# A change to a kernel

A Trainium2 kernel in Tile. Each change is traced through the code before it is run; then its result is given, and at the end why.

## The inputs

From the reference program:

~~~python
kernel_name = 'mk_flamingo_gated_d1_seqx_r2_1afa08'
~~~

The reference program's inputs, by name, type and shape:

~~~text
x: float32 [4, 2048, 512]
ctx_1024: float32 [4, 77, 512]
g_xattn: float32 [1]
g_ffn: float32 [1]
L0_xattn_ln_gamma: float32 [512]
L0_xattn_ln_beta: float32 [512]
L0_xattn_w_q: float32 [512, 1024]
L0_xattn_w_kv: float32 [512, 2048]
L0_xattn_w_out: float32 [1024, 512]
L0_xattn_b_out: float32 [512]
L0_xattn_gate: float32 [1]
L0_ffn_gate_w: float32 [10, 512]
L0_ffn_gate_b: float32 [10]
L0_ffn_expert_w: float32 [8, 512, 512]
L0_ffn_expert_b: float32 [8, 512]
~~~

## The kernel

This version passes the check below. Parts that the changes do not touch are left out, as marked.

~~~python
from contextlib import ExitStack
import concourse.bass as bass
import concourse.tile as tile
from concourse import mybir
from concourse.masks import make_identity
from concourse._compat import with_exitstack
F32 = mybir.dt.float32
BF16 = mybir.dt.bfloat16
I32 = mybir.dt.int32
U32 = mybir.dt.uint32
AF = mybir.ActivationFunctionType
ALU = mybir.AluOpType
AX = mybir.AxisListType
PSUM = bass.MemoryType.PSUM
ENG = mybir.EngineType
P = 128
# ... lines 17 to 19 left out
def kernel_body(
    ctx: ExitStack,
    tc: tile.TileContext,
    x: bass.AP,
    ctx_in: bass.AP,
    g_xattn: bass.AP,
    g_ffn: bass.AP,
    ln_gamma: bass.AP,
    ln_beta: bass.AP,
    w_q: bass.AP,
    w_kv: bass.AP,
    w_out: bass.AP,
    b_out: bass.AP,
    gate: bass.AP,
    gate_w: bass.AP,
    gate_b: bass.AP,
    expert_w: bass.AP,
    expert_b: bass.AP,
    out: bass.AP,
):
    nc = tc.nc
    B, S, D = x.shape
    SK = ctx_in.shape[1]
    INNER = w_q.shape[1]
    DH = 64
    H = INNER // DH
    NPAIR = H // 2
    NC = D // P
    NE = expert_w.shape[0]
    NG = gate_w.shape[0]
    assert NPAIR * P == INNER and NPAIR == 8
    W2 = 2 * SK
    COLS = H * SK
    NKC = -(-(COLS + 1) // P)
    KLAST = COLS + 1 - (NKC - 1) * P
    PADC = NKC * P
    TPB = S // P
    NT = B * TPB
    T = NT * P
    SCALE = DH ** -0.5
    ROW = 528
    NRB = 9
# ... lines 62 to 68 stand in the diff
    oft = of.rearrange("(t p) d -> t p d", p=P)
    const = ctx.enter_context(tc.tile_pool(name="const", bufs=1))
# ... lines 71 to 77 stand in the diff
        return ps_m.tile([P, 512], F32, tag="mm", name=name)
    ident = const.tile([P, P], F32, name="ident")
    make_identity(nc, ident)
    eps_t = const.tile([P, 1], F32, name="eps_t")
    nc.gpsimd.memset(eps_t, EPS)
    eps2_t = const.tile([P, 1], F32, name="eps2_t")
    nc.gpsimd.memset(eps2_t, EPS * EPS)
    ones_b = const.tile([P, P], BF16, name="ones_b")
    nc.gpsimd.memset(ones_b, 1.0)
    upper = const.tile([P, P], BF16, name="upper")
    nc.gpsimd.memset(upper, 1.0)
    nc.gpsimd.affine_select(
        upper, upper, pattern=[[1, P]], compare_op=ALU.is_gt, fill=0.0,
        base=0, channel_multiplier=-1,
    )
    iota_e = const.tile([P, NG], F32, name="iota_e")
    nc.gpsimd.iota(iota_e, [[1, NG]], base=0, channel_multiplier=0, allow_small_or_imprecise_dtypes=True)
    rowoff = const.tile([1, 2 * NG], BF16, name="rowoff")
    nc.gpsimd.memset(rowoff, float(BIG))
    for k in range(2):
        for e in range(NE):
            nc.gpsimd.memset(rowoff[:, k * NG + e : k * NG + e + 1], float(e * CAP))
    tokid = const.tile([P, NT], I32, name="tokid")
    nc.gpsimd.iota(tokid, [[P, NT]], base=0, channel_multiplier=1)
    onehot = const.tile([P, P], F32, name="onehot")
    nc.gpsimd.memset(onehot, 0.0)
    nc.gpsimd.memset(onehot[0:1, KLAST - 1 : KLAST], 1.0)
    attns = []
    for n in range(2):
        a = const.tile([P, COLS + 1], F32, name=f"attn{n}")
        nc.gpsimd.memset(a[:, COLS:], 1.0)
        attns.append(a)
    rows = []
    for n in range(NRB):
# ... lines 112 to 125 stand in the diff
    gbias = const.tile([P, NG], F32, name="gbias")
    bout = const.tile([P, D], F32, name="bout")
    nc.gpsimd.memset(bout, 0.0)
    gwb = const.tile([P, NG, D], F32, name="gwb")
    nc.gpsimd.dma_start(gam, ln_gamma.rearrange("(c p) -> p c", p=P))
    nc.gpsimd.dma_start(bet, ln_beta.rearrange("(c p) -> p c", p=P))
    for n, g in enumerate((g_xattn, gate, g_ffn)):
        nc.gpsimd.dma_start(gates[:, n : n + 1], g.partition_broadcast(P))
    nc.gpsimd.dma_start(gbias, gate_b.partition_broadcast(P))
    nc.gpsimd.dma_start(bout[0:1, :], b_out.unsqueeze(0))
    tg = const.tile([P, 3], F32, name="tg")
    nc.scalar.activation(tg, gates, AF.Tanh)
    gx = const.tile([P, 1], F32, name="gx")
    nc.vector.tensor_mul(gx, tg[:, 0:1], tg[:, 1:2])
    gf = tg[:, 2:3]
    big = const.tile([P, NE * NC * D], F32, name="big")
    we = big.rearrange("p (e c d) -> p e c d", e=NE, c=NC)
    o = 0
    wqT = big[:, o : o + NPAIR * D].rearrange("p (j d) -> p j d", j=NPAIR)
    o += NPAIR * D
    wout = big[:, o : o + NPAIR * D].rearrange("p (j d) -> p j d", j=NPAIR)
    o += NPAIR * D
    kT = big[:, o : o + NPAIR * B * SK].rearrange("p (j k) -> p j k", j=NPAIR)
    o += NPAIR * B * SK
    vT = big[:, o : o + NPAIR * B * SK].rearrange("p (j k) -> p j k", j=NPAIR)
    o += NPAIR * B * SK
    assert o <= NE * NC * D
    m_sb = const.tile([P, NC, COLS], F32, name="m_sb")
    vw = const.tile([P, NKC, D], F32, name="vw")
    with tc.tile_pool(name="setup", bufs=1) as sp, tc.tile_pool(name="wstream", bufs=4) as wsp:
        cn = sp.tile([SK, B, D], F32, name="cn")
        nc.sync.dma_start(cn, ctx_in.rearrange("b k d -> k b d"))
        cT = sp.tile([P, NC, B * SK], F32, name="cT")
        for c in range(NC):
            ptr = tr_tile(f"ctr{c}")
            for b in range(B):
                nc.tensor.transpose(
                    ptr[:, b, :SK], cn[:, b, c * P : (c + 1) * P], ident[:SK, :SK]
                )
            nc.vector.tensor_copy(
                cT[:, c, :].rearrange("p (b k) -> p b k", b=B), ptr[:, :, :SK]
            )
        for s in range(INNER // P):
            w = wsp.tile([P, NC, 2 * P], F32, tag="ws", name=f"wkv{s}")
# ... lines 170 to 172 left out
            for half in range(2):
                j = 2 * s + half
                pk = mm_tile(f"pkv{j}")
                for c in range(NC):
                    nc.tensor.matmul(
                        pk[:, : B * SK],
                        w[:, c, half * P : (half + 1) * P],
                        cT[:, c, :],
                        start=(c == 0),
                        stop=(c == NC - 1),
                    )
                dst = kT[:, j, :] if j < NPAIR else vT[:, j - NPAIR, :]
                if half:
                    nc.vector.tensor_copy(dst, pk[:, : B * SK])
                else:
                    nc.scalar.copy(dst, pk[:, : B * SK])
        for c in range(NC):
            w = wsp.tile([P, INNER], F32, tag="ws", name=f"wq{c}")
            nc.sync.dma_start(w, w_q[c * P : (c + 1) * P, :])
            for g in range(NPAIR // 4):
                ptr = tr_tile(f"qtr{c}_{g}")
                for jj in range(4):
                    j = 4 * g + jj
                    nc.tensor.transpose(ptr[:, jj, :], w[:, j * P : (j + 1) * P], ident)
                nc.vector.tensor_copy(
                    wqT[:, 4 * g : 4 * g + 4, c * P : (c + 1) * P], ptr
                )
        nc.sync.dma_start(wout, w_out.rearrange("(j p) n -> p j n", p=P))
    work = ctx.enter_context(tc.tile_pool(name="work", bufs=2))
    small = ctx.enter_context(tc.tile_pool(name="small", bufs=3))
    def fill_blk(v, b, src):
        for hh in range(2):
            r = slice(hh * DH, (hh + 1) * DH)
            nc.gpsimd.tensor_copy(
                v[r, :, hh * SK : (hh + 1) * SK], src[r, :, b * SK : (b + 1) * SK]
            )
    def build_m(b):
        for j0, j1 in ((0, 3), (3, 6), (6, 8)):
            for c in range(NC):
                pm = mm_tile(f"pm{b}_{c}_{j0}")
                for j in range(j0, j1):
                    nc.tensor.matmul(
                        pm[:, (j - j0) * W2 : (j - j0 + 1) * W2],
                        wqT[:, j, c * P : (c + 1) * P],
                        kblk[:, j, :],
                        start=True,
                        stop=True,
                    )
                nc.scalar.copy(m_sb[:, c, j0 * W2 : j1 * W2], pm[:, : (j1 - j0) * W2])
    def build_vw(b):
        for k in range(NKC):
            js = [j for j in range(NPAIR) if j * W2 < (k + 1) * P and (j + 1) * W2 > k * P]
            last = k == NKC - 1
            pv = mm_tile(f"pv{b}_{k}")
            for n, j in enumerate(js):
                a = j * GAP + P + k * P - j * W2
                nc.tensor.matmul(
                    pv,
                    vblk[:, a : a + P],
                    wout[:, j, :],
                    start=(n == 0),
                    stop=(n == len(js) - 1 and not last),
                )
# ... lines 236 to 242 stand in the diff
        nc.gpsimd.memset(t, 1.0)
        e12.append(t)
    def stile(tag, i, n=1, dt=F32):
        return small.tile([P, n], dt, tag=tag, name=f"{tag}_{i}")
    def load_x(i):
        xt = work.tile([P, D], F32, tag="x", name=f"x_{i}", bufs=5)
        nc.sync.dma_start(xt, xf[i])
        xs[i] = xt
    def norm_stats(key, src):
        st = stile("st" + key[0], key, 6)
        nc.vector.bn_stats(st, src)
        mv = stile("mv" + key[0], key, 2)
        nc.vector.bn_aggr(mv, st)
        mvs[key] = mv
    def norm_root(key):
        twice, mv = key[0] == "a", mvs[key]
        sd = stile("sd" + key[0], key)
        nc.scalar.activation(
            sd,
            mv[:, 1:2],
            AF.Sqrt,
            bias=eps2_t if twice else eps_t,
            scale=1.0 + EPS if twice else 1.0,
        )
        sds[key] = sd
    def norm_shift(key):
        mv, sd = mvs.pop(key), sds.pop(key)
        rs = stile("rs" + key[0], key)
        nc.vector.reciprocal(rs, sd)
        nb = stile("nb" + key[0], key)
        nc.vector.scalar_tensor_tensor(nb, mv[:, 0:1], -1.0, rs, ALU.mult, ALU.mult)
        norms[key] = rs, nb
    def norm_apply(key, dst, src):
        rs, nb = norms.pop(key)
        nc.scalar.activation(dst, src, AF.Identity, bias=nb, scale=rs)
    def input_transpose(i):
        y = ys.pop(i)
        ptr = tr_tile(f"xtr{i}")
        for c in range(NC):
            nc.tensor.transpose(ptr[:, c, :], y[:, c * P : (c + 1) * P], ident)
        xnT = work.tile([P, NC, P], F32, tag="xnT", name=f"xnT_{i}", bufs=2)
        for c in range(NC):
            nc.scalar.activation(
                xnT[:, c, :],
                ptr[:, c, :],
                AF.Identity,
                bias=bet[:, c : c + 1],
                scale=gam[:, c : c + 1],
            )
        xnTs[i] = xnT
    def heads(t):
# ... lines 294 to 300 stand in the diff
                scs[i][:, n0:n1],
                xnTs[i][:, c, :],
                m_sb[:, c, n0:n1],
                start=(c == 0),
                stop=(c == NC - 1),
            )
    def softmax_exp(i):
        s, a = heads(scs.pop(i)), heads(attns[i % 2])
        xnTs.pop(i)
        mx, nm, sm = (stile(t, i, H) for t in ("mx", "nmx", "sm"))
        nc.vector.tensor_reduce(mx, s, AX.X, ALU.max)
        nc.vector.tensor_scalar(nm, mx, -SCALE, None, ALU.mult)
        for h in range(H):
            nc.scalar.activation(
                a[:, h, :],
                s[:, h, :],
                AF.Exp,
                bias=nm[:, h : h + 1],
                scale=SCALE,
                accum_out=sm[:, h : h + 1],
            )
        smxs[i] = sm
    def softmax_div(i):
        a = heads(attns[i % 2])
        ri = stile("ri", i, H)
        nc.vector.reciprocal(ri, smxs.pop(i))
        nc.vector.tensor_tensor(
            a, a, ri.unsqueeze(2).to_broadcast([P, H, SK]), ALU.mult
        )
    def attn_transpose(i, g):
        attn = attns[i % 2]
        k0 = 4 * g
        n = min(4, NKC - k0)
        ptr = tr_tile(f"atr{i}_{g}")
        aT = work.tile([P, 4, P], F32, tag="aT", name=f"aT_{i}_{g}", bufs=3)
        for k in range(k0, k0 + n):
            m = KLAST if k == NKC - 1 else P
            nc.tensor.transpose(ptr[:m, k - k0, :], attn[:, k * P : k * P + m], ident)
        full = n if k0 + n < NKC else n - 1
        nc.scalar.copy(aT[:, :full, :], ptr[:, :full, :])
        if full < n:
            nc.scalar.copy(aT[:KLAST, full, :], ptr[:KLAST, full, :])
        aTs[i, g] = aT
    def attend(i):
        po = mm_tile(f"po{i}")
        for k in range(NKC):
            m = KLAST if k == NKC - 1 else P
            nc.tensor.matmul(
                po,
                aTs[i, k // 4][:m, k % 4, :],
                vw[:m, k, :],
                start=(k == 0),
                stop=(k == NKC - 1),
# ... lines 354 to 360 stand in the diff
    def gate_logits(i, e0, e1):
        if e0 == 0:
            pgs[i] = stile("pg", i, NG)
        for e in range(e0, e1):
            prod = work.tile([P, D], F32, tag="prod", name=f"prod_{i}_{e}", bufs=1)
            nc.vector.tensor_tensor_reduce(
                prod,
                hrs[i][:, :D],
                gwb[:, e, :],
                1.0,
                gbias[:, e : e + 1],
                ALU.mult,
                ALU.add,
                pgs[i][:, e : e + 1],
            )
    csum = [small.tile([P, 2, NG], BF16, tag="cs", name="cs_init")]
    nc.vector.memset(csum[0], 0.0)
    counted = {}
    def choose(i):
        pg = pgs.pop(i)
        v8, i8 = stile("v8", i, 8), stile("i8", i, 8, U32)
        nc.vector.max(v8, pg)
        nc.vector.max_index(i8, v8, pg)
        msk = small.tile([P, 2, NG], BF16, tag="msk", name=f"msk_{i}")
        nc.vector.tensor_tensor(
            msk,
            iota_e.unsqueeze(1).to_broadcast([P, 2, NG]),
            i8[:, 0:2].unsqueeze(2).to_broadcast([P, 2, NG]),
            ALU.is_equal,
        )
        c1 = small.tile([P, 2, NG], BF16, tag="cs", name=f"cs_{i}")
        nc.vector.tensor_tensor(c1, csum[0], msk, ALU.add)
        nc.scalar.activation(
            e12[i % 3][:, 1:2], v8[:, 0:1], AF.Exp, bias=v8[:, 1:2], scale=-1.0
        )
        nc.gpsimd.tensor_copy(hrs[i][:, D + 2 : D + 3].bitcast(I32), tokid[:, i : i + 1])
        i8s[i], msks[i], counted[i] = i8, msk, csum[0]
        csum[0] = c1
    def weigh(i):
        w2, dn, rd = stile("w2", i, 2), stile("dn", i), stile("rd", i)
        nc.vector.scalar_tensor_tensor(
            w2, i8s.pop(i)[:, 0:2], float(NE), e12[i % 3], ALU.is_lt, ALU.mult
        )
# ... lines 404 to 412 stand in the diff
        nc.tensor.matmul(
            pp[:, : 2 * NG],
            ones_b,
            counted.pop(i).rearrange("p k e -> p (k e)"),
# ... lines 417 to 422 stand in the diff
        )
        dst = small.tile([P, 2], I32, tag="dst", name=f"dst_{i}")
        with nc.allow_low_precision("row numbers are whole and below 2^24"):
            nc.vector.tensor_reduce(dst, pos, AX.X, ALU.add)
        for k in range(2):
            ins = nc.gpsimd.indirect_dma_start(
                out=hb[k],
                out_offset=bass.IndirectOffsetOnAxis(ap=dst[:, k : k + 1], axis=0),
                in_=hr[:, :].bitcast(I32),
                in_offset=None,
                bounds_check=NROWS - 1,
                oob_is_err=False,
# ... lines 435 to 440 stand in the diff
    def step(i):
        if is_tile(i + 4):
            load_x(i + 4)
        if is_tile(i + 1):
            if (i + 1) % TPB == 0:
                build_m((i + 1) // TPB)
            scores(i + 1, 0)
        if is_tile(i + 2):
            input_transpose(i + 2)
        for g in range(3):
            if is_tile(i):
                attn_transpose(i, g)
            if is_tile(i + 1) and g < 2:
                scores(i + 1, g + 1)
        if is_tile(i + 1):
            softmax_exp(i + 1)
        if is_tile(i):
            attend(i)
        if (i + 1) % TPB == 0 and is_tile(i + 1):
            build_vw((i + 1) // TPB)
        if is_tile(i - 1):
            gate_logits(i - 1, EARLY, NG)
            choose(i - 1)
        if is_tile(i + 4):
            norm_stats(f"a{i + 4}", xs[i + 4])
        if is_tile(i + 3):
            ys[i + 3] = work.tile([P, D], F32, tag="y", name=f"y_{i + 3}", bufs=2)
            norm_apply(f"a{i + 3}", ys[i + 3], xs[i + 3])
        if is_tile(i + 4):
            norm_root(f"a{i + 4}")
        if is_tile(i + 1):
            softmax_div(i + 1)
        if is_tile(i):
            residual(i)
            norm_stats(f"h{i}", x1s[i])
            norm_root(f"h{i}")
        if is_tile(i + 4):
# ... lines 478 to 483 stand in the diff
            hrs[i] = rows[i % NRB]
            norm_apply(f"h{i}", hrs[i][:, :D], x1s.pop(i))
            gate_logits(i, 0, EARLY)
        if (i + 2) % TPB == TPB // 2 and i + 2 < NT - TPB:
# ... lines 488 to 592 stand in the diff
            in_=of,
            in_offset=bass.IndirectOffsetOnAxis(ap=tok, axis=0),
            bounds_check=T - 1,
            oob_is_err=False,
        )
# ... lines 598 to 648 stand in the diff
            out_offset=bass.IndirectOffsetOnAxis(ap=tok, axis=0),
            in_=acc,
            in_offset=None,
            bounds_check=T - 1,
            oob_is_err=False,
        )
# ... lines 655 to 726 stand in the diff
    'L0_ffn_gate_w', 'L0_ffn_gate_b', 'L0_ffn_expert_w', 'L0_ffn_expert_b',
]
_OUTS = [((4, 2048, 512), 'float32')]
def kernel(**inputs):
    import numpy as _np
    import concourse.bacc as _bacc
    import concourse.tile as _tile
    from concourse import mybir as _mybir
    from concourse.bass_utils import run_bass_kernel_spmd as _run
    nc = _bacc.Bacc("TRN2", target_bir_lowering=False, num_devices=1)
    arrays, args = {}, []
    for name in _INS:
        a = _np.ascontiguousarray(inputs[name])
        arrays[f"in_{name}_dram"] = a
        args.append(nc.dram_tensor(f"in_{name}_dram", a.shape, _mybir.dt.from_np(a.dtype), kind="ExternalInput").ap())
    for i, (shape, dtype) in enumerate(_OUTS):
        dt = _mybir.dt.from_np(_np.dtype(dtype))
        args.append(nc.dram_tensor(f"out_{i}_dram", shape, dt, kind="ExternalOutput").ap())
    with _tile.TileContext(nc) as tc:
        kernel_body(tc, *args)
    r = _run(nc, [arrays], core_ids=[0])
    got = tuple(r.results[0][f"out_{i}_dram"] for i in range(len(_OUTS)))
    return got[0]
~~~

## The check

Each version is built for the chip and then run in the instruction-level simulator with its race detector on. The run must end, and the outputs must be finite and agree with the reference within bounds. A version can fail by a data race, a semaphore race, a deadlock, NaN or inf, wrong values, a read of memory that it has not written, or a refusal by the build. The simulator fills memory that was never written with NaN and refuses most reads of bytes that still belong to an earlier tile. Tile gives a tile its slot at its first write; tiles of one tag take their slots in the order in which the code first writes them, while other ready work may be reordered; a deadlock over slots is found when the kernel is built.

## Change 1, to the kernel above

~~~diff
--- before.py
+++ after.py
@@ -62,7 +62,11 @@
     CAP = T
     NROWS = NE * CAP
     BIG = 4 * NROWS
-    NS = NT + NE
+    N1 = 16
+    NA = NT - N1
+    EVER = NT - 13
+    SNAP = NT - 5
+    MAGIC = 1.5 * 2.0**30
     GAP = W2 + P
     xf = x.flatten_outer_dims().rearrange("(t p) d -> t p d", p=P)
     of = out.flatten_outer_dims()
@@ -71,7 +75,7 @@
     ps_s = ctx.enter_context(tc.tile_pool(name="ps_s", bufs=1, space=PSUM))
     ps_t = ctx.enter_context(tc.tile_pool(name="ps_t", bufs=2, space=PSUM))
     ps_m = ctx.enter_context(tc.tile_pool(name="ps_m", bufs=3, space=PSUM))
-    hb = [tc.dram_tile([NROWS + 1, ROW], I32, name=f"hb{k}") for k in range(2)]
+    hb = [tc.dram_tile([NROWS + P, ROW], I32, name=f"hb{k}") for k in range(2)]
     def tr_tile(name):
         return ps_t.tile([P, 4, P], F32, tag="tr", name=name)
     def mm_tile(name):
@@ -112,14 +116,16 @@
         r = const.tile([P, ROW], F32, name=f"row{n}")
         nc.gpsimd.memset(r[:, D:], 0.0)
         rows.append(r)
-    nc.gpsimd.memset(rows[0][0:1, :D], 0.0)
-    nc.gpsimd.memset(rows[0][0:1, D + 2 : D + 3].bitcast(I32), BIG)
+    nc.gpsimd.memset(rows[0][:, :D], 0.0)
+    nc.gpsimd.memset(rows[0][:, D + 2 : D + 3].bitcast(I32), BIG)
     for k in range(2):
-        nc.gpsimd.dma_start(hb[k][NROWS : NROWS + 1, :], rows[0][0:1, :].bitcast(I32))
-    kblk = const.tile([P, NPAIR, W2], F32, name="kblk")
-    vblk = const.tile([P, NPAIR * GAP + P], F32, name="vblk")
-    for blk in (kblk, vblk):
-        nc.gpsimd.memset(blk, 0.0)
+        nc.gpsimd.dma_start(hb[k][NROWS:, :], rows[0][:, :].bitcast(I32))
+    blks = const.tile([P, NE * D], F32, name="blks")
+    assert NPAIR * (W2 + GAP) + P <= NE * D
+    nc.gpsimd.memset(blks, 0.0)
+    kblk = blks[:, : NPAIR * W2].rearrange("p (j k) -> p j k", j=NPAIR)
+    vblk = blks[:, NPAIR * W2 : NPAIR * (W2 + GAP) + P]
+    eb = blks[:, : NE * D].rearrange("p (e d) -> p e d", e=NE)
     gam = const.tile([P, NC], F32, name="gam")
     bet = const.tile([P, NC], F32, name="bet")
     gates = const.tile([P, 3], F32, name="gates")
@@ -236,7 +242,7 @@
             if last:
                 nc.tensor.matmul(pv, onehot, bout, start=False, stop=True)
             nc.scalar.copy(vw[:, k, :], pv)
-    xs, xnTs, ys, scs, aTs, pos_, x1s, hrs, mvs, sds, norms, pgs, i8s, v8s, msks, smxs = ({} for _ in range(16))
+    xs, xnTs, ys, scs, aTs, pos_, x1s, hrs, mvs, sds, norms, pgs, i8s, v8s, msks, smxs, pps = ({} for _ in range(17))
     e12 = []
     for n in range(3):
         t = const.tile([P, 2], F32, name=f"e12_{n}")
@@ -294,7 +300,7 @@
         return t[:, :COLS].rearrange("p (h k) -> p h k", k=SK)
     def scores(i, g):
         if g == 0:
-            scs[i] = ps_s.tile([P, COLS], F32, tag="sc", name=f"sc_{i}")
+            scs[i] = ps_s.tile([P, 3 * 512], F32, tag="sc", name=f"sc_{i}")
         n0, n1 = g * 512, min((g + 1) * 512, COLS)
         for c in range(NC):
             nc.tensor.matmul(
@@ -354,7 +360,7 @@
             )
         pos_[i] = po
     def residual(i):
-        x1 = work.tile([P, D], F32, tag="x1", name=f"x1_{i}", bufs=3)
+        x1 = work.tile([P, D], F32, tag="x1", name=f"x1_{i}", bufs=2)
         nc.vector.scalar_tensor_tensor(x1, pos_.pop(i), gx, xs.pop(i), ALU.mult, ALU.add)
         nc.sync.dma_start(oft[i], x1)
         x1s[i] = x1
@@ -404,9 +410,9 @@
         nc.vector.tensor_scalar(dn, w2[:, 0:1], w2[:, 1:2], TINY, ALU.add, ALU.max)
         nc.vector.reciprocal(rd, dn)
         nc.vector.tensor_scalar(hrs[i][:, D : D + 2], w2, rd, gf, ALU.mult, ALU.mult)
-    def dispatch(i):
-        msk, hr = msks.pop(i), hrs.pop(i)
-        pp = mm_tile(f"pp{i}")
+    def place(i):
+        msk = msks[i]
+        pps[i] = pp = mm_tile(f"pp{i}")
         m2 = msk.rearrange("p k e -> p (k e)")
         nc.tensor.matmul(pp[:, : 2 * NG], upper, m2, start=True, stop=False)
         nc.tensor.matmul(pp[:, : 2 * NG], ones_b[0:1, :], rowoff, start=False, stop=False)
@@ -417,6 +423,8 @@
             start=False,
             stop=True,
         )
+    def dispatch(i):
+        msk, hr, pp = msks.pop(i), hrs.pop(i), pps.pop(i)
         pos = small.tile([P, 2, NG], F32, tag="pos", name=f"pos_{i}")
         nc.vector.tensor_tensor(
             pos, pp[:, : 2 * NG].rearrange("p (k e) -> p k e", k=2), msk, ALU.mult
@@ -435,6 +443,9 @@
             )
             tc.declare_no_dep(ins.ins, group="scatter", reason="rows of one bucket differ")
             tc.add_to_no_dep_group("scatter", ins.ins)
+            if i > SNAP:
+                tc.declare_no_dep(ins.ins, group="block", reason="blocks full by tile SNAP")
+                tc.add_to_no_dep_group("late", ins.ins)
     EARLY = 5
     def is_tile(i):
         return 0 <= i < NT
@@ -478,6 +489,7 @@
             norm_shift(f"a{i + 4}")
         if is_tile(i - 1):
             weigh(i - 1)
+            place(i - 1)
             dispatch(i - 1)
         if is_tile(i):
             norm_shift(f"h{i}")
@@ -488,105 +500,154 @@
             fill_blk(kblk, (i + 2) // TPB + 1, kT)
             fill_blk(gapped[:, :, P:], (i + 2) // TPB + 1, vT)
         if i == NT - TPB + 1:
+            nc.sync.dma_start(eb, expert_b.partition_broadcast(P))
             for e in range(NE):
                 nc.sync.dma_start(we[:, e], expert_w[e].rearrange("(c p) n -> p c n", p=P))
     gapped = vblk[:, : NPAIR * GAP].rearrange("p (j g) -> p j g", j=NPAIR)
     fill_blk(kblk, 0, kT)
     fill_blk(gapped[:, :, P:], 0, vT)
-    with tc.manual_schedule():
-        for i in range(-4, NT + 1):
-            step(i)
-            if i == -4:
-                nc.sync.dma_start(gwb, gate_w.partition_broadcast(P))
-    pc = mm_tile("pc")
-    nc.tensor.matmul(
-        pc[:, : 2 * NG], ones_b, csum[0].rearrange("p k e -> p (k e)"), start=True, stop=True
-    )
     ph = ctx.enter_context(tc.tile_pool(name="ph2", bufs=1))
-    eb = m_sb.rearrange("p c n -> p (c n)")[:, : NE * D].rearrange("p (e d) -> p e d", e=NE)
-    nc.sync.dma_start(eb, expert_b.partition_broadcast(P))
-    cnt = ph.tile([P, 2, NE], F32, name="cnt")
-    nc.vector.tensor_copy(
-        cnt, pc[:, : 2 * NG].rearrange("p (k e) -> p k e", k=2)[:, :, :NE]
-    )
-    it = ph.tile([P, NS], F32, name="it")
-    nc.gpsimd.iota(it, [[1, NS]], base=0, channel_multiplier=0, allow_small_or_imprecise_dtypes=True)
-    i128 = ph.tile([P, NT], F32, name="i128")
-    nc.gpsimd.iota(i128, [[P, NT]], base=0, channel_multiplier=0, allow_small_or_imprecise_dtypes=True)
+    it128 = ph.tile([P, NT], F32, name="it128")
+    nc.gpsimd.iota(it128, [[P, NT]], base=0, channel_multiplier=0, allow_small_or_imprecise_dtypes=True)
     iota_p = ph.tile([P, 1], F32, name="iota_p")
     nc.gpsimd.iota(iota_p, [[0, 1]], base=0, channel_multiplier=1, allow_small_or_imprecise_dtypes=True)
-    o = NE * NT
-    cmp = vblk[:, :o].rearrange("p (e t) -> p e t", e=NE)
-    nt = ph.tile([P, 2, NE], F32, name="nt")
-    send = ph.tile([P, 2, NE], F32, name="send")
-    for k in range(2):
+    ecap = ph.tile([P, NE], F32, name="ecap")
+    nc.gpsimd.iota(ecap, [[CAP, NE]], base=-NROWS, channel_multiplier=0, allow_small_or_imprecise_dtypes=True)
+    tri = ph.tile([P, NE, NE], F32, name="tri")
+    nc.gpsimd.memset(tri, 0.0)
+    for e in range(NE):
+        nc.gpsimd.memset(tri[:, e, : e + 1], 1.0)
+    drow = ph.tile([P, 3, NE], F32, name="drow")
+    nc.gpsimd.memset(drow, float(BIG))
+    early = ph.tile([P, NE + 1], F32, name="early")
+    nc.gpsimd.memset(early, 0.0)
+    base = ph.tile([P, NE], F32, name="base")
+    dbase = ph.tile([P, NE - 1], F32, name="dbase")
+    cnt = ph.tile([P, 2, NE], F32, name="cnt")
+    full = ph.tile([P, 3, NE], F32, name="full")
+    rem = ph.tile([P, NE], F32, name="rem")
+    ends = ph.tile([P, 3, NE], F32, name="ends")
+    prow = ph.tile([P, 2, NE], F32, name="prow")
+    sums = ph.tile([P, NE, NE], F32, name="sums")
+    pidx = ph.tile([P, 2, NE], I32, name="pidx")
+    nrow = ph.tile([P, 2], I32, name="nrow")
+    sizes = (N1, NA, NT)
+    starts = [ph.tile([P, n], I32, name=f"starts{t}") for t, n in enumerate(sizes)]
+    which = [ph.tile([P, n], I32, name=f"which{t}") for t, n in enumerate(sizes)]
+    m_flat = m_sb.rearrange("p c n -> p (c n)")
+    hTs = [
+        m_flat[:, n * D : (n + 1) * D].rearrange("p (c k) -> p c k", k=P) for n in range(6)
+    ]
+    scr = m_flat[:, 6 * D :]
+    assert NT * (2 * NE + 1) <= NC * COLS - 6 * D
+    def count_rows(cs):
+        pc = mm_tile("pc")
+        nc.tensor.matmul(
+            pc[:, : 2 * NG], ones_b, cs.rearrange("p k e -> p (k e)"), start=True, stop=True
+        )
+        return pc[:, : 2 * NG].rearrange("p (k e) -> p k e", k=2)[:, :, :NE]
+    def whole(dst, src):
+        nc.vector.tensor_scalar(dst, src, -(P - 1) / 2.0, MAGIC, ALU.add, ALU.add)
+        nc.vector.tensor_scalar(dst, dst, -MAGIC, None, ALU.add)
+    def running(dst, v):
         nc.vector.tensor_tensor(
-            cmp,
-            cnt[:, k, :].unsqueeze(2).to_broadcast([P, NE, NT]),
-            i128.unsqueeze(1).to_broadcast([P, NE, NT]),
-            ALU.is_gt,
-        )
-        nc.vector.tensor_reduce(nt[:, k, :], cmp, AX.X, ALU.add)
-    nc.vector.tensor_copy(send, nt)
-    for e in range(1, NE):
+            sums, v.unsqueeze(1).to_broadcast([P, NE, NE]), tri, ALU.mult
+        )
+        nc.vector.tensor_reduce(dst, sums, AX.X, ALU.add)
+    def fill_table(t, first, room):
+        n = sizes[t]
+        ge, gm = (
+            room[:, m * n * NE : (m + 1) * n * NE].rearrange("p (s e) -> p s e", e=NE)
+            for m in range(2)
+        )
+        f = room[:, 2 * n * NE : 2 * n * NE + n]
         nc.vector.tensor_tensor(
-            send[:, :, e : e + 1], send[:, :, e : e + 1], send[:, :, e - 1 : e], ALU.add
-        )
-    end = ph.tile([P, 2, NE + 1], F32, name="end")
-    nc.vector.memset(end[:, :, NE:], 0.0)
-    nc.vector.tensor_tensor(end[:, :, :NE], send, nt, ALU.subtract)
-    nc.vector.scalar_tensor_tensor(
-        end[:, :, :NE], end[:, :, :NE], float(P), cnt, ALU.mult, ALU.add
-    )
-    dend = ph.tile([P, 2, NE], F32, name="dend")
-    nc.vector.tensor_tensor(dend, end[:, :, 1:], end[:, :, :NE], ALU.subtract)
-    drow = ph.tile([P, 2, NE], F32, name="drow")
-    nc.vector.tensor_scalar(drow, nt, -float(P), float(CAP), ALU.mult, ALU.add)
-    idx2 = ph.tile([P, 2, NS], I32, name="idx2")
-    ei = ph.tile([P, 2, NS], I32, name="ei")
-    ge = vblk[:, o : o + NS * NE].rearrange("p (s e) -> p s e", e=NE)
-    o += NS * NE
-    gm = vblk[:, o : o + NS * NE].rearrange("p (s e) -> p s e", e=NE)
-    o += NS * NE
-    f1, f2, f3 = (vblk[:, o + n * NS : o + (n + 1) * NS] for n in range(3))
-    def per_tile(v):
-        return v.unsqueeze(1).to_broadcast([P, NS, NE])
-    for k in range(2):
+            ge,
+            it128[:, :n].unsqueeze(2).to_broadcast([P, n, NE]),
+            ends[:, t, :].unsqueeze(1).to_broadcast([P, n, NE]),
+            ALU.is_ge,
+        )
         nc.vector.tensor_tensor(
-            ge, it.unsqueeze(2).to_broadcast([P, NS, NE]), per_tile(send[:, k, :]), ALU.is_ge
-        )
-        nc.vector.tensor_reduce(f1, ge, AX.X, ALU.add)
-        nc.vector.tensor_scalar(ei[:, k, :], f1, float(NE - 1), None, ALU.min)
-        nc.vector.tensor_tensor(gm, ge, per_tile(drow[:, k, :]), ALU.mult)
-        nc.vector.tensor_reduce(f2, gm, AX.X, ALU.add)
-        nc.vector.scalar_tensor_tensor(f2, it, float(P), f2, ALU.mult, ALU.add)
-        nc.vector.tensor_scalar(f2, f2, iota_p, -float(NROWS), ALU.add, ALU.add)
-        nc.vector.tensor_tensor(gm, ge, per_tile(dend[:, k, :]), ALU.mult)
-        nc.vector.tensor_reduce(f3, gm, AX.X, ALU.add)
-        nc.vector.scalar_tensor_tensor(f3, it, -float(P), f3, ALU.mult, ALU.add)
-        nc.vector.tensor_scalar(f3, f3, end[:, k, 0:1], None, ALU.add)
-        nc.vector.scalar_tensor_tensor(f2, f3, iota_p, f2, ALU.is_gt, ALU.mult)
-        nc.vector.tensor_scalar(idx2[:, k, :], f2, float(NROWS), None, ALU.add)
-    slots = [(k, s) for k in range(2) for s in range(NS)]
-    hss, toks, accs, hsTs, turn = {}, {}, {}, {}, [0, 0]
+            gm, ge, drow[:, t, :].unsqueeze(1).to_broadcast([P, n, NE]), ALU.mult
+        )
+        nc.vector.tensor_reduce(f, gm, AX.X, ALU.add)
+        nc.vector.scalar_tensor_tensor(f, f, first, it128[:, :n], ALU.add, ALU.add)
+        nc.vector.tensor_scalar(starts[t], f, float(NROWS), None, ALU.min)
+        nc.vector.tensor_reduce(f, ge, AX.X, ALU.add)
+        nc.vector.tensor_scalar(which[t], f, float(NE - 1), None, ALU.min)
+    def early_table():
+        running(ends[:, 0, :], full[:, 0, :])
+        nc.vector.tensor_scalar(
+            drow[:, 0, : NE - 1], full[:, 0, : NE - 1], -1.0, float(CAP), ALU.mult, ALU.add
+        )
+        fill_table(0, 0.0, work.tile([P, D], F32, tag="prod", name="scr1", bufs=1))
+        nc.vector.tensor_scalar(early[:, 1:], ends[:, 0, :], float(N1 * P), None, ALU.min)
+        nc.vector.tensor_tensor(base, early[:, 1:], early[:, :NE], ALU.subtract)
+        nc.vector.tensor_tensor(dbase, base[:, 1:], base[:, : NE - 1], ALU.subtract)
+        nc.vector.tensor_scalar(dbase, dbase, float(CAP), None, ALU.add)
+    def first_table(pc):
+        nc.vector.tensor_copy(cnt, pc)
+        whole(full[:, 1, :], cnt[:, 0, :])
+        nc.vector.tensor_tensor(rem, full[:, 1, :], base, ALU.subtract)
+        running(ends[:, 1, :], rem)
+        nc.vector.tensor_tensor(drow[:, 1, : NE - 1], dbase, rem[:, : NE - 1], ALU.subtract)
+        fill_table(1, base[:, 0:1], scr)
+    def second_table():
+        whole(full[:, 2, :], cnt[:, 1, :])
+        running(ends[:, 2, :], full[:, 2, :])
+        nc.vector.tensor_scalar(
+            drow[:, 2, : NE - 1], full[:, 2, : NE - 1], -1.0, float(CAP), ALU.mult, ALU.add
+        )
+        fill_table(2, 0.0, scr)
+        for k in range(2):
+            nc.vector.tensor_copy(nrow[:, k : k + 1], ends[:, k + 1, NE - 1 :])
+    def part_table():
+        f = full[:, 1:, :]
+        nc.vector.tensor_scalar(prow, f, iota_p, None, ALU.add)
+        nc.vector.tensor_tensor(cnt, prow, cnt, ALU.is_lt)
+        nc.vector.tensor_tensor(
+            prow, prow, ecap.unsqueeze(1).to_broadcast([P, 2, NE]), ALU.add
+        )
+        nc.vector.tensor_tensor(prow, prow, cnt, ALU.mult)
+        nc.vector.tensor_scalar(pidx, prow, float(NROWS), None, ALU.add)
+    ring = rows[(NT % NRB) :] + [
+        attns[a][:, v * ROW : (v + 1) * ROW] for a in range(2) for v in range(2)
+    ]
+    assert NT % NRB == 1
+    ring += [rows[0]]
+    px = []
+    hss, toks, accs, hsTs, exps, pes, turn = {}, {}, {}, {}, {}, {}, [0, 0]
     def slot_load(n):
-        k, s = slots[n]
-        hs = rows[turn[0] % NRB]
+        k, t, s = order[n]
+        hs = ring[turn[0] % len(ring)]
         turn[0] += 1
-        nc.gpsimd.indirect_dma_start(
-            out=hs[:, :].bitcast(I32),
-            out_offset=None,
-            in_=hb[k],
-            in_offset=bass.IndirectOffsetOnAxis(ap=idx2[:, k, s : s + 1], axis=0),
-            bounds_check=NROWS,
-            oob_is_err=True,
-        )
+        if t is None:
+            nc.gpsimd.indirect_dma_start(
+                out=hs[:, :].bitcast(I32),
+                out_offset=None,
+                in_=hb[k],
+                in_offset=bass.IndirectOffsetOnAxis(ap=pidx[:, k, s : s + 1], axis=0),
+                bounds_check=NROWS + P - 1,
+                oob_is_err=True,
+            )
+        else:
+            r = nc.values_load(
+                starts[t][0:1, s : s + 1],
+                engines=[ENG.SP],
+                min_val=0,
+                max_val=NROWS,
+                skip_runtime_bounds_check_because="the table clamps it",
+            )
+            ins = nc.sync.dma_start(hs[:, :].bitcast(I32), hb[k][bass.ds(r, P), :])
+            if t == 0:
+                tc.declare_no_dep(ins.ins, group="late", reason="blocks full by tile SNAP")
+                tc.add_to_no_dep_group("block", ins.ins)
         hss[n] = hs
-    def slot_acc(n, tag="x", bufs=5):
-        k, s = slots[n]
+    def slot_acc(n):
+        k = order[n][0]
         tok = hss[n][:, D + 2 : D + 3].bitcast(I32)
         toks[n] = tok
-        acc = work.tile([P, D], F32, tag=tag, name=f"acc_{n}", bufs=bufs)
+        acc = work.tile([P, D], F32, tag="x", name=f"acc_{n}", bufs=5)
         ins = nc.gpsimd.indirect_dma_start(
             out=acc,
             out_offset=None,
@@ -598,51 +659,48 @@
         tc.declare_no_dep(ins.ins, group=f"sc{k}", reason="tokens of one pass differ")
         tc.add_to_no_dep_group(f"ga{k}", ins.ins)
         accs[n] = acc
-    hT4 = [
-        attns[n // 2][:, n % 2 * D : (n % 2 + 1) * D].rearrange("p (c k) -> p c k", k=P)
-        for n in range(4)
-    ]
-    def slot_tr(n, rare=False):
+    def slot_tr(n):
         hs = hss[n]
         ptr = tr_tile(f"str{n}")
         for c in range(NC):
             nc.tensor.transpose(ptr[:, c, :], hs[:, c * P : (c + 1) * P], ident)
-        if rare:
-            hsT = work.tile([P, NC, P], F32, tag="aT", name=f"hsT_{n}", bufs=3)
-        else:
-            hsT = hT4[turn[1] % 4]
-            turn[1] += 1
+        hsT = hTs[turn[1] % len(hTs)]
+        turn[1] += 1
         nc.scalar.copy(hsT, ptr)
         hsTs[n] = hsT
-    def slot_mm(n):
-        k, s = slots[n]
-        e = nc.values_load(
-            ei[0:1, k, s : s + 1],
-            engines=[ENG.PE, ENG.DVE],
-            min_val=0,
-            max_val=NE - 1,
-            skip_runtime_bounds_check_because="the table clamps it",
-        )
+    def slot_pe(n):
+        k, t, s = order[n]
+        if t is None:
+            e = s
+            w = we[:, e]
+        else:
+            e = nc.values_load(
+                which[t][0:1, s : s + 1],
+                engines=[ENG.PE, ENG.DVE],
+                min_val=0,
+                max_val=NE - 1,
+                skip_runtime_bounds_check_because="the table clamps it",
+            )
+            w = we[:, bass.ds(e, 1)].rearrange("p e c d -> p (e c) d")
         hsT = hsTs.pop(n)
-        pe = mm_tile(f"pe{n}")
+        if n % 2:
+            pe = mm_tile(f"pe{n}")
+        else:
+            pe = px[0][:, n // 2 % 3 * 512 : (n // 2 % 3 + 1) * 512]
         for c in range(NC):
-            nc.tensor.matmul(
-                pe,
-                hsT[:, c, :],
-                we[:, bass.ds(e, 1), c, :].rearrange("p e d -> p (e d)"),
-                start=(c == 0),
-                stop=(c == NC - 1),
-            )
-        hs, acc = hss.pop(n), accs[n]
-        t = work.tile([P, D], F32, tag="y", name=f"yb_{n}", bufs=2)
-        nc.vector.tensor_tensor(
-            t, pe, eb[:, bass.ds(e, 1), :].rearrange("p e d -> p (e d)"), ALU.add
-        )
+            nc.tensor.matmul(pe, hsT[:, c, :], w[:, c, :], start=(c == 0), stop=(c == NC - 1))
+        exps[n], pes[n] = e, pe
+    def slot_out(n):
+        k, t, s = order[n]
+        e, pe, hs, acc = exps.pop(n), pes.pop(n), hss.pop(n), accs[n]
+        b = eb[:, e] if t is None else eb[:, bass.ds(e, 1), :].rearrange("p e d -> p (e d)")
+        tt = work.tile([P, D], F32, tag="y", name=f"yb_{n}", bufs=2)
+        nc.vector.tensor_tensor(tt, pe, b, ALU.add)
         nc.vector.scalar_tensor_tensor(
-            acc, t, hs[:, D + k : D + k + 1], acc, ALU.mult, ALU.add
+            acc, tt, hs[:, D + k : D + k + 1], acc, ALU.mult, ALU.add
         )
     def slot_put(n):
-        k, s = slots[n]
+        k = order[n][0]
         acc, tok = accs.pop(n), toks.pop(n)
         ins = nc.gpsimd.indirect_dma_start(
             out=of,
@@ -655,72 +713,96 @@
         tc.declare_no_dep(ins.ins, group=f"sc{k}", reason="tokens of one pass differ")
         tc.declare_no_dep(ins.ins, group=f"ga{k}", reason="tokens of one pass differ")
         tc.add_to_no_dep_group(f"sc{k}", ins.ins)
-    ALWAYS = NS - 16
-    nsum = ph.tile([P, 2], I32, name="nsum")
-    nc.vector.tensor_copy(nsum, send[:, :, NE - 1])
-    count = [
-        nc.values_load(
-            nsum[0:1, k : k + 1],
+    order = [(0, 0, s) for s in range(N1)]
+    order += [(0, 1, s) for s in range(EVER - N1)]
+    order += [(0, None, e) for e in range(NE)]
+    half = len(order)
+    order += [(1, 2, s) for s in range(EVER)]
+    order += [(1, None, e) for e in range(NE)]
+    M = len(order)
+    others = [(0, 1, s) for s in range(EVER - N1, NA)]
+    others += [(1, 2, s) for s in range(EVER, NT)]
+    order += others
+    def rest(k):
+        count = nc.values_load(
+            nrow[0:1, k : k + 1],
             min_val=0,
-            max_val=NS,
-            skip_runtime_bounds_check_because="a count of tiles",
-        )
-        for k in range(2)
-    ]
-    order, block = [], {}
-    for k in range(2):
-        for s in range(ALWAYS + 4):
-            if s >= ALWAYS and s % 2 == ALWAYS % 2:
-                block[len(order)] = (count[k], s)
-            order.append(k * NS + s)
-    M = len(order)
-    half = M // 2
-    inside = {p + d for p in block for d in range(2)}
-    def rest(k):
-        with tc.If(count[k] > ALWAYS + 4):
-            for s in range(ALWAYS + 4, NS, 2):
-                if s > ALWAYS + 4:
-                    turn[0] -= 2
-                ns = [k * NS + s, k * NS + s + 1]
-                for n in ns:
+            max_val=T,
+            skip_runtime_bounds_check_because="a count of rows",
+        )
+        with tc.If(count > (EVER - (0 if k else N1)) * P):
+            for n in range(M, len(order)):
+                if order[n][0] == k:
+                    for part in (slot_load, slot_acc, slot_tr, slot_pe, slot_out, slot_put):
+                        part(n)
+    def tail(q):
+        i = NT - 1
+        if q in (1, 2, 3):
+            gate_logits(i, 3 * q - 3, 3 * q if q < 3 else NG)
+        elif q == 4:
+            choose(i)
+        elif q == 5:
+            place(i)
+            pc = count_rows(csum[0])
+            weigh(i)
+            dispatch(i)
+            first_table(pc)
+        elif q == 7:
+            second_table()
+        elif q == 8:
+            part_table()
+    with tc.manual_schedule():
+        for i in range(-4, NT - 1):
+            if i == SNAP + 2:
+                whole(full[:, 0, :], count_rows(csum[0])[:, 0, :])
+            if i == NT - 2:
+                for n in range(5):
                     slot_load(n)
-                for n in ns:
-                    slot_acc(n, "x1", 3)
-                for n in ns:
-                    slot_tr(n, True)
-                for n in ns:
-                    slot_mm(n)
-                for n in ns:
-                    slot_put(n)
-    with tc.manual_schedule():
-        for q in range(-5, M + 1):
-            if q == half:
-                rest(0)
+            step(i)
+            if i == -4:
+                nc.sync.dma_start(gwb, gate_w.partition_broadcast(P))
+            if i == SNAP + 2:
+                early_table()
+        for n in range(3):
+            slot_acc(n)
+        i = NT - 1
+        px.append(ps_s.tile([P, 3 * 512], F32, tag="sc", name="px"))
+        attn_transpose(i, 0)
+        attn_transpose(i, 1)
+        slot_tr(0)
+        slot_tr(1)
+        slot_load(5)
+        slot_pe(0)
+        attn_transpose(i, 2)
+        attend(i)
+        gate_logits(i - 1, EARLY, NG)
+        choose(i - 1)
+        slot_out(0)
+        weigh(i - 1)
+        place(i - 1)
+        dispatch(i - 1)
+        residual(i)
+        norm_stats(f"h{i}", x1s[i])
+        norm_root(f"h{i}")
+        norm_shift(f"h{i}")
+        hrs[i] = rows[i % NRB]
+        norm_apply(f"h{i}", hrs[i][:, :D], x1s.pop(i))
+        slot_tr(2)
+        for q in range(1, M + 1):
             if q + 5 < M:
-                slot_load(order[q + 5])
-            if 0 <= q - 1 and q - 1 not in inside:
-                slot_put(order[q - 1])
-            for p in range(max(q, 0), min(q + 3, M)):
-                if q == max(p - 2, half if p >= half else -2):
-                    slot_acc(order[p])
-            if 0 <= q + 2 < M and q + 2 not in inside and q not in inside:
-                slot_tr(order[q + 2])
-            if q in block:
-                for p in range(q + 2, min(q + 4, M)):
-                    if p not in inside:
-                        slot_tr(order[p])
-                r, s = block[q]
-                pair = order[q : q + 2]
-                with tc.If(r > s):
-                    for n in pair:
-                        slot_tr(n, True)
-                    for n in pair:
-                        slot_mm(n)
-                    for n in pair:
-                        slot_put(n)
-            elif 0 <= q < M and q not in inside:
-                slot_mm(order[q])
-        rest(1)
+                slot_load(q + 5)
+            slot_put(q - 1)
+            for p in range(q, min(q + 3, M)):
+                if q == max(p - 2, half if p >= half else 0):
+                    slot_acc(p)
+            if q + 2 < M:
+                slot_tr(q + 2)
+            if q < M:
+                slot_pe(q)
+                slot_out(q)
+            tail(q)
+        for k in range(2):
+            rest(k)
 _INS = [
     'x', 'ctx_1024', 'g_xattn', 'g_ffn', 'L0_xattn_ln_gamma', 'L0_xattn_ln_beta',
     'L0_xattn_w_q', 'L0_xattn_w_kv', 'L0_xattn_w_out', 'L0_xattn_b_out', 'L0_xattn_gate',
~~~

### Trace

1. Hunks in order.
- Constants: N1=16, NA, EVER, SNAP, MAGIC.
- `hb` grows to NROWS+P rows, and a 128-row dummy block replaces the single dummy row.
- `kblk`, `vblk` and the expert bias `eb` share `blks`.
- `sc` becomes [P,1536] in PSUM; `x1` drops from 3 bufs to 2.
- `dispatch` splits into `place` plus `dispatch`, with no-dep groups "block" and "late".
- The `eb` load moves into step 49.
- New tables: starts, which, pidx, nrow.
- A ring of row buffers; hTs in `m_sb`; `px` in ps_s.
- `slot_mm` splits into `slot_pe` and `slot_out`; the last steps interleave with the first slots; `rest(0)` and `rest(1)` both go last.

2. Sizes. x is (4,2048,512), so NT=64, TPB=16, NC=4, NA=48, EVER=51, SNAP=59. Three score groups and build_m's groups of three pairs need 64 < SK <= 85; 77 is typical, giving COLS=1232. The old `eb` view inside m_sb and the new assert on `blks` suggest NE=8: 8*(154+282)+128 = 3616 <= 4096. The scr assert gives 64*17 = 1088 <= 4928-3072 = 1856. The early room needs 16*17 = 272 of 512 columns. The attn views end at 1056 <= 1233. All of these fit.

3. PSUM. Is there room? sc takes 1536*4 = 6144 B, three banks. COLS*4 already exceeded two banks, so it occupied three padded banks before. ps_t takes 2 and ps_m takes 3, total 8. Each `px` third is exactly one bank, so no matmul output crosses a bank. `px` is first written in slot_pe(0), after softmax_exp(63) in step(62) read the last sc tile, so its slot is free by then.

4. Shared `blks`. Does `eb` destroy live K or V blocks? fill_blk runs at i+2 = 8, 24, 40, filling batches 1 to 3. build_m(3) and build_vw(3) run at i=47. The `eb` DMA is issued at i=49 into the same tile, so Tile orders it after those reads. The zero fill precedes every fill_blk.

5. `whole`. At MAGIC = 1.5*2^30 one fp32 unit is 128. A count of 127 gives 63.5, which rounds to 0; 128 gives 64.5, which rounds to 128; 0 gives -63.5, which rounds to 0. The result is a floor to whole blocks. The skill's Vector engine page states that compute is fp32, so the addition rounds as needed.

6. Table 0. For block s, the sum over finished experts of (CAP - full_e), plus 128*s, is e*CAP + (128*s - end_{e-1}), the right row. Past the last expert BIG is added and the min clamps to NROWS, where 128 initialised rows lie; NROWS+127 is in bounds. `drow` column NE-1 keeps its memset BIG because only `: NE - 1` is written.

7. Table 1. base_e holds the rows of expert e taken early. first = base_0, and the increments dbase_e - rem_e sum to base_e + e*CAP - ends_{e-1}. This continues exactly after the early blocks. Table 2 repeats table 0's form for pass 1. `part_table` gives e*CAP + full_e + p where below the count, else NROWS. It overwrites cnt at q=8, after second_table read cnt[:,1] at q=7. Partial loads begin near q=46, long after.

8. Snapshot. Does "full by tile SNAP" hold? step(i) runs choose(i-1), so before step(61) csum[0] is cs_59. Those rows are scattered by dispatch(59) in step(60). The loads for slots 0 to 4 come before step(62). Scatters with i > 59 write positions at or above the counted totals, so they never touch a block full at 59. The declared pair block/late is therefore true by address, for t == 0 only; the scatters up to 59 remain dependencies. Table 1 loads carry no exemption and start at q=11, after dispatch(63) at q=5.

9. Ring. NT%9 = 1, so slots 0 to 4 use rows[1..5], last held by tiles 55 to 59, all dispatched. Slot 5 takes rows[6] (tile 60, dispatched in step 61). Slot 6 at q=1 takes rows[7] (61, step 62). Slot 7 at q=2 takes rows[8] (62, dispatched before the loop). Slots 8 to 11 take attn views from q=3, after attn_transpose(63). Slot 12 takes rows[0] at q=7, while tile 63 dispatches at q=5. Every reader comes earlier in the code.

10. Slots and deadlock. Tag x: at slot_acc(0..2) x_63 and three accs fill 4 of 5. At q=1 put(0) precedes acc(3), and x_63 ended in residual(63). At q=half, three accs start after put(half-1). x1 with 2 bufs: x1_i is finished by norm_apply in the same step, apart from its store. Tag mm with 3: po63, pp62, pe1 and so on, each read before three later writes; at q=5 pp63 and pc are read at once. No wait points forward in code order.

11. Tail work. The last step(63) is written out: attn_transpose, attend, choose(62), residual, norm, dispatch(62). gate_logits(63) covers 0-3, 3-6, 6-NG; the e0==0 call allocates pg. choose comes at q=4, place at q=5, then count_rows(csum[0]) reads cs_63. Tile 63 is counted.

12. Output order. Early gathers run before residual(63) stores its tile; could a needed row be unwritten? Early rows are tokens of tiles up to 59, stored already and tracked. rest(0) runs after pass 1: its gathers are exempt only from sc0, so they wait for pass-1 scatters, and addition commutes. rest(1) waits for rest(0). The thresholds 35*128 and 51*128 match the slots always run.

13. hTs and scr. The last m_sb reader is scores(63) in step(62). slot_tr(0) comes later, and scr starts at 6*D, disjoint from the six hTs. The dynamic `we` view merges e of size 1 with c, which keeps a legal moving operand, 512 columns.

14. Space. `blks` replaces 4928+9536 B with 16384 B, +1920. x1 gives back 2048. The ph tiles change by a few hundred bytes. The exact total is not formed here; growth is near zero.

15. Weighing. No fault followed from the printed lines. The riskiest access is the early `hb[k][bass.ds(r, P), :]` load beside late scatters; it is closed by `if i > SNAP` with the counts taken at `i == SNAP + 2`. The remaining doubt is SBUF room, and how the builder treats the no-dep groups. The forecast is a pass.

Verdict before the run: it passes the check (chance of passing: 75 in 100).

### Result

The version failed with a data race.

~~~text
RaceCondition: Single-core race (core 0)
WRITE(row6_126) without proper synchronization with prior op READ(row6_126) that updates DMASW1_49 to 272, but this WRITE only waited on DMASW1_49 >= 256. Both are SDMA packets (numbered per (queue, engine) ring, over the whole run, in the order their producers registered them): prior is packets on SWDGE queue 0 (qPoolDynamic) engines 0,1,2,3,4,5,6,7,8,9,10,11,12,13,14,15 (#129 on engine 0); current is packets on HWDGE queue of SP (qSPDynamicHW) engines 0,1,2,3,4,5,6,7,8,9,10,11,12,13,14,15 (#156 on engine 0): different DMA queues, and nothing but a waited semaphore orders packets across queue [cut]
Prior Instruction I-10644 :  PL DMACopy wait:S[Pool_49]>=137 out=[dt.int32@hb0_69_set:[[528, 65664], [1, 528]]] in=[dt.int32@row6_126_set:[[528, 128], [1, 528]], dt.int32@dst_60_10640_set:[[2, 128], [1, 1]], R[Pool_val_65535_10642]] queue=qPoolDynamic mode=Copy oob_is_err=False cce_op=AluOpType.bypass single_packet=False ant_dge_precooked=False  update:S[DMASW1_49]+=16
Current Instruction I-10875 :  SP DMACopy wait:S[Pool_49]>=137 out=[dt.int32@row6_126_set:[[528, 128], [1, 528]], R64[SP_bcreg0_lo:SP_bcreg0_hi]] in=[dt.int32@hb0_69_set:R[SP_tmp_19934][[528, 128], [1, 528]], R64[SP_bcreg0_lo:SP_bcreg0_hi]] queue=qSPDynamicHW mode=Copy oob_is_err=True cce_op=AluOpType.bypass single_packet=False ant_dge_precooked=True  update:S[DMAHW4_49]+=16
~~~

## Trying a fix

The prior instruction is tile 60's scatter from `row6` into `hb0`; it brings DMASW1_49 to 272. The current one is an SP block load that overwrites `row6` after waiting only for 256. Tile 60 used rows[60 % 9] = rows[6], and `ring` starts at rows[1], so slot 5 takes it. Both instructions are declared in the block/late pair, which rests on disjoint `hb` rows but also drops the dependency over the row buffer. The line at fault is `if t == 0:`. Slots 6, 7 and 12 have the same slip with tiles 61, 62 and 63. A repair can restore these waits. Only slots 0 to 4, n <= 59 - (64 - 9), first reuse rows whose scatters are not late, so the exemption is narrowed at the load and remains for those. The message is cut after "across queue".

~~~diff
--- before.py
+++ after.py
@@ -640,5 +640,5 @@
             )
             ins = nc.sync.dma_start(hs[:, :].bitcast(I32), hb[k][bass.ds(r, P), :])
-            if t == 0:
+            if t == 0 and n <= SNAP - (NT - NRB):
                 tc.declare_no_dep(ins.ins, group="late", reason="blocks full by tile SNAP")
                 tc.add_to_no_dep_group("block", ins.ins)
~~~

Slots 5 to 15 again wait for earlier scatters, so rows 6, 7, 8 and 0 are overwritten only after being read. Slots 0 to 4 keep the early overlap; their rows belonged to tiles 55 to 59, whose scatters never join "late". Each new wait points backwards in code order, including tile 63's scatter waiting for slots 5 to 10, so no cycle appears, and no space changes. The risk is a later fault in the tables or tail that the race hid. Chance of passing: 76 in 100.

The patched version passed the check.

The run confirms that restoring the dropped dependencies ends this race and that no other fault shows in the check; the patched version was not run on a chip. It cures the fault but orders more than needed. Slots 8 to 11 and 13 to 15 share no row buffer with a late scatter, and slot 5 shares one only with tile 60. Pairs such as slot 5 with tile 61 and slot 11 with tile 63 are ordered again, though they share no row buffer and touch different rows of `hb`; an exemption chosen per pair would leave them free. Slots 13 to 15 would gain nothing from that, since the SP queue issues their loads after those of slots 5, 6, 7 and 12, which must wait for tiles 60 to 63 in any case.

## Why change 1 failed

A declared exemption covers the whole pair of instructions, while its reason, "blocks full by tile SNAP", is true of `hb` only. Before the change no "late" group existed, so the loads kept their dependencies on the rows.

A run on the chip could go wrong too: the Trainium skill's page "DMA: Bandwidth & Descriptors" states that nothing orders DMAs across the 16 engines and that the ordering an author has is the completion semaphore, and these two DMAs are on different queues. The SP load could overwrite tile 60's row before the scatter reads it. Whether timing would expose this is not run.

The trace in hindsight. Step 8 named the two exemptions and closed them on `hb` addresses alone: "The declared pair block/late is therefore true by address". It never asked which other buffers the two instructions share; `msk, hr, pp = msks.pop(i), hrs.pop(i), pps.pop(i)` on one side and `hs[:, :].bitcast(I32)` on the other lead to that question.

Step 9 then met the very pair, "Slot 5 takes rows[6] (tile 60, dispatched in step 61)", and closed it with "Every reader comes earlier in the code". That takes issue order for completion, and assumes that Tile still tracked the row. Its rows[7], rows[8] and rows[0] findings fail the same way. The arithmetic in it is right; joining it to step 8 shows the race before the run.

Step 15 named the early `hb` load as riskiest but closed it with `if i > SNAP`, which concerns only `hb`.

To carry over. When a change declares two DMAs free of dependency because their DRAM ranges differ, list every operand that both touch, SBUF side included, and check that no pair so exempted reuses one buffer that either of them writes, unless something else still orders the two.
